# A change to a kernel

A Trainium2 kernel in Tile for eight cores. Each change is traced through the code before it is run; then its result is given, and at the end why.

## The inputs

From the reference program:

~~~python
kernel_name = 'mk_conv_preact_d2_conv_nchw512_e6a6fe'
~~~

The reference program's inputs, by name, type and shape, before any split over the cores:

~~~text
x: bfloat16 [16, 512, 64, 64]
L0_conv_K_w: bfloat16 [49, 512]
L0_conv_K_b: bfloat16 [49]
L0_conv_conv0_w: bfloat16 [512, 512]
L0_conv_conv0_b: bfloat16 [512]
L0_conv_ln_w: bfloat16 [512, 7, 7]
L0_conv_ln_b: bfloat16 [512, 7, 7]
L0_conv_conv1_w: bfloat16 [512, 512]
L0_conv_conv1_b: bfloat16 [512]
L1_conv_WA: bfloat16 [128, 512]
L1_conv_bA: bfloat16 [128]
L1_conv_WB: bfloat16 [128, 512]
L1_conv_bB: bfloat16 [128]
L1_conv_WV: bfloat16 [128, 512]
L1_conv_bV: bfloat16 [128]
L1_conv_WR: bfloat16 [512, 128]
L1_conv_bR: bfloat16 [512]
~~~

## The kernel

This version passes the check below.

~~~python
import numpy as np
from concourse import bass, mybir
from concourse.replica_groups import get_cc_xor_peer_info
F32 = mybir.dt.float32
BF = mybir.dt.bfloat16
ALU = mybir.AluOpType
ACTF = mybir.ActivationFunctionType
AX = mybir.AxisListType
N_CORES = 8
NB = 2
CB = 4
HW = 4096
KK = 49
def input_shard_spec():
    return {"x": (("core_a", "core_b", "hbm"), None, None, None)}
def bc(ap, *shape):
    return ap.to_broadcast(list(shape))
def kernel(tc, ins, outs):
    nc = tc.nc
    out = outs[0].rearrange("b (k p) h w -> b k p (h w)", p=128)
    xin = ins["x"].rearrange("b (k p) h w -> b k p (h w)", p=128)
    eye_np = np.eye(128, dtype=np.float32)
    grp_np = np.kron(np.eye(8), np.ones((16, 16))).astype(np.float32) / 16.0
    m8_np = np.tile(np.eye(8, dtype=np.float32), (16, 1))
    eye_d = nc.inline_tensor(eye_np, name="eyec")
    grp_d = nc.inline_tensor(grp_np, name="grpc")
    m8_d = nc.inline_tensor(m8_np, name="m8c")
    from contextlib import ExitStack
    with ExitStack() as es:
        cst = es.enter_context(tc.sbuf_pool(name="cst", bufs=1))
        big = es.enter_context(tc.sbuf_pool(name="big", bufs=1))
        wrk = es.enter_context(tc.sbuf_pool(name="wrk", bufs=2))
        ps = es.enter_context(tc.psum_pool(name="ps", bufs=1))
        dram = es.enter_context(tc.tile_pool(name="dram", bufs=1, space=bass.MemoryType.DRAM))
        es.enter_context(nc.allow_non_contiguous_dma(reason="small weight loads"))
        land = dram.tile([7, NB, CB, 128, HW], BF, name="land")
        cc = es.enter_context(tc.collective(replica_groups=[list(range(8))], shared_outs=[land[:]], sems=NB * CB))
        def ptile(shape, dt, tag, bufs):
            return ps.tile(shape, dt, name=tag, tag=tag, bufs=bufs)
        eye = cst.tile([128, 128], BF, name="eye")
        eyef = cst.tile([128, 128], F32, name="eyef")
        grp = cst.tile([128, 128], F32, name="grp")
        m8 = cst.tile([128, 8], F32, name="m8")
        grpn = cst.tile([128, 128], F32, name="grpn")
        zero = cst.tile([128, 1], BF, name="zero")
        nc.vector.memset(zero[:], 0.0)
        onesf = cst.tile([128, 128], F32, name="onesf")
        onesb = cst.tile([128, 128], BF, name="onesb")
        allf = cst.tile([128, 128], F32, name="allf")
        xs_t = [big.tile([128, CB, HW], BF, name=f"x{b}") for b in range(NB)]
        nc.sync.dma_start(out=eyef[:], in_=eye_d[:, :])
        for k in range(CB):
            nc.sync.dma_start(out=xs_t[0][:, k, :], in_=xin[0, k])
        st_a = big.tile([128, HW], BF, name="st_a", tag="cvn")
        st_b = big.tile([128, 8 * 7 * 64], BF, name="st_b", tag="D", bufs=3)
        kw_n = st_b[:KK, 0:512]
        w_n = [st_a[:, 2048 * i:2048 * (i + 1)].rearrange("p (o c) -> p o c", c=512) for i in range(2)]
        wabv_n = st_b[:, 512:2048].rearrange("p (i c) -> p i c", c=512)
        wr_n = st_b[:, 2048:2560].rearrange("p (o c) -> p o c", c=128)
        nc.scalar.dma_start(out=grp[:], in_=grp_d[:, :])
        nc.scalar.dma_start(out=kw_n, in_=ins["L0_conv_K_w"][:, :])
        nc.scalar.dma_start(out=m8[:], in_=m8_d[:, :])
        for i, wn in enumerate(("L0_conv_conv0_w", "L0_conv_conv1_w")):
            nc.scalar.dma_start(out=w_n[i], in_=ins[wn].rearrange("(o p) c -> p o c", p=128))
        def colvec(name):
            t = cst.tile([128, 4], BF, name=name + "_b")
            nc.scalar.dma_start(out=t[:], in_=ins[name][:].rearrange("(k p) -> p k", p=128))
            f = cst.tile([128, 4], F32, name=name + "_f")
            nc.vector.tensor_copy(f[:], t[:])
            return f
        b0 = colvec("L0_conv_conv0_b")
        b1 = colvec("L0_conv_conv1_b")
        bR = colvec("L1_conv_bR")
        lnw = cst.tile([128, 4, KK], BF, name="lnw")
        lnb = cst.tile([128, 4, KK], BF, name="lnb")
        nc.scalar.dma_start(out=lnw[:], in_=ins["L0_conv_ln_w"].rearrange("(k p) i j -> p k (i j)", p=128))
        nc.scalar.dma_start(out=lnb[:], in_=ins["L0_conv_ln_b"].rearrange("(k p) i j -> p k (i j)", p=128))
        babv = cst.tile([1, 384], BF, name="babv")
        for i, n in enumerate(("L1_conv_bA", "L1_conv_bB", "L1_conv_bV")):
            nc.scalar.dma_start(out=babv[:, i * 128:(i + 1) * 128], in_=ins[n][:].rearrange("(a m) -> a m", a=1))
        for i, wn in enumerate(("L1_conv_WA", "L1_conv_WB", "L1_conv_WV")):
            nc.scalar.dma_start(out=wabv_n[:, i], in_=ins[wn][:, :])
        nc.scalar.dma_start(out=wr_n, in_=ins["L1_conv_WR"].rearrange("(o p) c -> p o c", p=128))
        for k in range(CB):
            nc.sync.dma_start(out=xs_t[1][:, k, :], in_=xin[1, k])
        nc.vector.tensor_scalar(grpn[:], grp[:], 1.0 / HW, None, ALU.mult)
        nc.vector.tensor_copy(eye[:], eyef[:])
        nc.vector.memset(onesf[:], 1.0)
        epst = cst.tile([128, 1], F32, name="epst")
        nc.vector.memset(epst[:], 1e-5)
        nc.vector.memset(onesb[:], 1.0)
        nc.vector.memset(allf[:], 1.0 / 128.0)
        def transposed(nat, rows, cols, dst_slice):
            nblk = (cols + 127) // 128
            t = ptile([128, 4, 128], BF, "tp", 2)
            for j in range(nblk):
                nc.tensor.transpose(t[:, j, :rows], nat[:, j * 128:(j + 1) * 128], eye[:rows, :rows])
            nc.scalar.copy(dst_slice, t[:, :nblk, :rows])
        kwT = cst.tile([128, 4, KK], BF, name="kwT")
        w0T = cst.tile([128, 4, 512], BF, name="w0T")
        w1T = cst.tile([128, 4, 512], BF, name="w1T")
        wabvT = cst.tile([128, 4, 384], BF, name="wabvT")
        wrT = cst.tile([128, 512], BF, name="wrT")
        transposed(kw_n, KK, 512, kwT[:])
        def late_weights():
            for i, dst in enumerate((w0T, w1T)):
                for o in range(4):
                    transposed(w_n[i][:, o], 128, 512, dst[:, :, o * 128:(o + 1) * 128])
            for i in range(3):
                transposed(wabv_n[:, i], 128, 512, wabvT[:, :, i * 128:(i + 1) * 128])
            for o in range(4):
                transposed(wr_n[:, o], 128, 128, wrT[:, o * 128:(o + 1) * 128].rearrange("p (a f) -> p a f", a=1))
        def finish_stats(t2, n, gmat, m_out, r_out, tagp):
            pst = ptile([128, 2, n], F32, "lg", 3)
            nc.tensor.matmul(pst[:].rearrange("p a n -> p (a n)"), gmat, t2.rearrange("p a n -> p (a n)"), start=True, stop=True)
            nc.vector.tensor_copy(m_out, pst[:, 0])
            var = wrk.tile([128, n], F32, name=tagp + "var")
            nc.vector.tensor_tensor(var[:], m_out, m_out, ALU.mult)
            nc.vector.tensor_tensor(var[:], pst[:, 1], var[:], ALU.subtract)
            nc.vector.tensor_scalar(var[:], var[:], 0.0, None, ALU.max)
            nc.scalar.activation(var[:], var[:], ACTF.Ln, bias=epst[:])
            nc.scalar.activation(r_out, var[:], ACTF.Exp, scale=-0.5)
        def moments(t2, j, mv):
            nc.vector.tensor_copy(t2[:, 0, j:j + 1], mv[:, 0:1])
            nc.vector.scalar_tensor_tensor(t2[:, 1, j:j + 1], mv[:, 0:1], mv[:, 0:1], mv[:, 1:2], ALU.mult, ALU.add)
        zrow = cst.tile([1, 98], BF, name="zrow")
        nc.vector.memset(zrow[:], 0.0)
        def front(b, S):
            x = xs_t[b]
            m4 = wrk.tile([128, CB], F32, name="m4")
            r4 = wrk.tile([128, CB], F32, name="r4")
            kws = wrk.tile([128, CB, KK], BF, name="kws")
            t2 = wrk.tile([128, 2, CB], F32, name="s1t2")
            for k in range(CB):
                st = wrk.tile([128, 8, 6], F32, name="s1st")
                for j in range(8):
                    nc.vector.bn_stats(st[:, j, :], x[:, k, j * 512:(j + 1) * 512])
                    if j % 4 == 3:
                        yield
                mv = wrk.tile([128, 2], F32, name="s1mv")
                nc.vector.bn_aggr(mv[:], st[:].rearrange("p a b -> p (a b)"))
                moments(t2, k, mv)
            finish_stats(t2[:], CB, grp[:], m4[:], r4[:], "s1")
            for k in range(CB):
                nc.vector.tensor_scalar(kws[:, k, :], kwT[:, k, :], r4[:, k:k + 1], None, ALU.mult)
            L = big.tile([128, 32, KK], F32, name="L", tag="L")
            for jj in range(4):
                pk = ptile([128, 8, KK], F32, "lg", 3)
                for j in range(8):
                    n0 = (jj * 8 + j) * 128
                    for k in range(CB):
                        nc.tensor.matmul(pk[:, j, :], x[:, k, n0:n0 + 128], kws[:, k, :], start=k == 0, stop=k == 3)
                nc.scalar.copy(L[:, jj * 8:(jj + 1) * 8, :], pk[:])
                yield
            m1 = wrk.tile([128, KK], F32, name="m1")
            nc.vector.tensor_reduce(m1[:], L[:].rearrange("p j k -> p k j"), AX.X, ALU.max)
            pm = ptile([KK, 128], F32, "lg", 3)
            nc.tensor.transpose(pm[:], m1[:], eyef[:])
            m49 = wrk.tile([KK, 1], F32, name="m49")
            nc.vector.tensor_reduce(m49[:], pm[:], AX.X, ALU.max)
            dm = wrk.tile([KK, KK], F32, name="dm")
            nc.vector.tensor_scalar(dm[:], eyef[:KK, :KK], m49[:], None, ALU.mult)
            pb = ptile([128, KK], F32, "lg", 3)
            nc.tensor.matmul(pb[:], onesf[:KK, :], dm[:], start=True, stop=True)
            mb = wrk.tile([128, KK], F32, name="mb")
            nc.vector.tensor_copy(mb[:], pb[:])
            nc.vector.tensor_tensor(L[:], L[:], bc(mb[:].rearrange("p (a k) -> p a k", a=1), 128, 32, KK), ALU.subtract)
            P = wrk.tile([128, 32, KK], BF, name="P", bufs=1)
            nc.scalar.activation(P[:], L[:], ACTF.Exp)
            yield
            acc = ptile([128, 5, KK], F32, "acc", 1)
            xTs = {}
            def trans(jj):
                tp = ptile([128, 2, 512], BF, "tp", 2)
                for j in range(2):
                    n0 = (jj * 2 + j) * 128
                    for k in range(CB):
                        nc.tensor.transpose(tp[:, j, k * 128:(k + 1) * 128], x[:, k, n0:n0 + 128], eye[:])
                if b == 0:
                    if jj % 8 == 0:
                        xTs["h"] = big.tile([128, 8, 2, 512], BF, name="xTw", tag="xs", bufs=2)
                    xT = xTs["h"][:, jj % 8]
                else:
                    xT = wrk.tile([128, 2, 512], BF, name="xT", tag="xT", bufs=2)[:]
                nc.scalar.copy(xT, tp[:])
                return xT
            xT_l = [trans(jj) for jj in range(16)] if b == 0 else None
            for jj in range(16):
                xT = xT_l[jj] if b == 0 else trans(jj)
                for j in range(2):
                    jt = jj * 2 + j
                    for k in range(CB):
                        nc.tensor.matmul(acc[:, k, :], xT[:, j, k * 128:(k + 1) * 128], P[:, jt, :],
                                         start=jt == 0 and k == 0, stop=jt == 31, skip_group_check=True)
                    nc.tensor.matmul(acc[:, 4, :], onesb[:], P[:, jt, :], start=False, stop=jt == 31,
                                     skip_group_check=True)
                yield
            if b == 0:
                late_weights()
            rs = wrk.tile([128, KK], F32, name="rs")
            nc.vector.reciprocal(rs[:], acc[:, 4, :])
            fm = wrk.tile([128, CB, KK], F32, name="fm", bufs=1)
            nc.vector.tensor_tensor(fm[:], acc[:, :4, :], bc(rs[:].rearrange("p (a k) -> p a k", a=1), 128, CB, KK), ALU.mult)
            f = wrk.tile([128, CB, KK], BF, name="f", bufs=1)
            for k in range(CB):
                nc.vector.tensor_scalar(f[:, k, :], fm[:, k, :], m4[:, k:k + 1], r4[:, k:k + 1], ALU.subtract, ALU.mult)
            ph = ptile([128, CB, KK], F32, "lg", 3)
            for o in range(CB):
                for k in range(CB):
                    nc.tensor.matmul(ph[:, o, :], w0T[:, k, o * 128:(o + 1) * 128], f[:, k, :], start=k == 0, stop=k == 3)
            yield
            h = wrk.tile([128, CB, KK], F32, name="h", bufs=1)
            nc.vector.tensor_tensor(h[:], ph[:], bc(b0[:].rearrange("p (k a) -> p k a", a=1), 128, CB, KK), ALU.add)
            st = wrk.tile([128, 6], F32, name="lst")
            nc.vector.bn_stats(st[:], h[:].rearrange("p a b -> p (a b)"))
            mv = wrk.tile([128, 2], F32, name="lmv")
            nc.vector.bn_aggr(mv[:], st[:])
            t2 = wrk.tile([128, 2, 1], F32, name="lt2")
            moments(t2, 0, mv)
            g = wrk.tile([128, 1], F32, name="lgm")
            r = wrk.tile([128, 1], F32, name="lgr")
            finish_stats(t2[:], 1, allf[:], g[:], r[:], "l")
            nc.vector.tensor_scalar(h[:], h[:], g[:, 0:1], r[:], ALU.subtract, ALU.mult)
            nc.vector.tensor_tensor(h[:], h[:], lnw[:], ALU.mult)
            nc.vector.tensor_tensor(h[:], h[:], lnb[:], ALU.add)
            hr = wrk.tile([128, CB, KK], BF, name="hr", bufs=1)
            nc.vector.tensor_scalar(hr[:], h[:], 0.0, None, ALU.max)
            yield
            pg = ptile([128, CB, KK], F32, "lg", 3)
            for o in range(CB):
                for k in range(CB):
                    nc.tensor.matmul(pg[:, o, :], w1T[:, k, o * 128:(o + 1) * 128], hr[:, k, :], start=k == 0, stop=k == 3)
            yield
            G = wrk.tile([128, CB, 7, 14], BF, name="G", bufs=1)
            nc.vector.memset(G[:, :, :, 0:7], 0.0)
            gf = wrk.tile([128, CB, KK], F32, name="gf", bufs=1)
            nc.vector.tensor_tensor(gf[:], pg[:], bc(b1[:].rearrange("p (k a) -> p k a", a=1), 128, CB, KK), ALU.add)
            for dy in range(7):
                nc.vector.tensor_tensor(G[:, :, :, 13 - dy], gf[:, :, 7 * dy:7 * dy + 7],
                                        bc(r4[:].rearrange("p (k a) -> p k a", a=1), 128, CB, 7), ALU.mult)
            gt = dram.tile([8 * 64 * 98 + 98], BF, name="gtaps", bufs=2)
            gtv = gt[:8 * 64 * 98].rearrange("(c k g t) -> c k g t", c=8, k=CB, g=16)
            for k in range(CB):
                nc.sync.dma_start(out=gtv[:, k], in_=G[:, k].rearrange("p w t -> p (w t)"))
            nc.sync.dma_start(out=gt[8 * 64 * 98:].rearrange("(p f) -> p f", p=1), in_=zrow[:])
            cy = wrk.tile([128, CB], F32, name="cy")
            nc.vector.tensor_reduce(cy[:], G[:].rearrange("p k a w -> p k (a w)"), AX.X, ALU.add)
            nc.vector.scalar_tensor_tensor(cy[:], cy[:], -1.0, m4[:], ALU.mult, ALU.mult)
            GS = big.tile([128, 64 * 98], BF, name="GS", tag="L")
            for s in range(14):
                o0 = 13 - s
                nc.sync.dma_start(out=GS[8 * s:8 * s + 8, :],
                                  in_=gt[o0:o0 + 8 * 64 * 98].rearrange("(c f) -> c f", c=8))
            S.update(x=x, m4=m4, cy=cy, GS=GS)
            yield
        PW = 68
        NR = 9
        PL = NR * PW
        RUN = 8 * PW + 4
        def conv(b, S):
            x, m4, cy, GS = S["x"], S["m4"], S["cy"], S["GS"]
            ysum, yss = S["ysum"], S["yss"]
            def load(k):
                xp = big.tile([128, 8, NR, PW], BF, name="xp", tag="xp", bufs=2)
                xr = x[:, k, :].rearrange("p (j e w) -> p e j w", e=8, w=64)
                nc.vector.tensor_copy(xp[:, 3:8, 0:8, 4:], xr[:, 0:5])
                nc.vector.tensor_copy(xp[:, 0:3, 1:9, 4:], xr[:, 5:8])
                mk = m4[:, k:k + 1]
                for dst in (xp[:, :, :, 0:4], xp[:, 0:3, 0, 4:], xp[:, 3:8, 8, 4:]):
                    zb = bc(zero[:].rearrange("p (a b) -> p a b", a=1) if len(dst.shape) == 3
                            else zero[:].rearrange("p (a b c) -> p a b c", a=1, b=1), *dst.shape)
                    nc.vector.tensor_scalar(dst, zb, mk, None, ALU.add)
                xpf = xp[:].rearrange("p a r w -> p (a r w)")
                xs = big.tile([128, 16 * RUN + 8], BF, name="xs", tag="xs", bufs=2)
                for s in range(14):
                    o0 = (s % 8) * PL + (s // 8) * PW
                    nc.sync.dma_start(out=xs[8 * s:8 * s + 8, :16 * RUN], in_=xpf[:, o0:o0 + RUN])
                return xs
            def taps(k, hh):
                D = big.tile([128, 8 * 7, 8, 8], BF, name="D", tag="D", bufs=3)
                src = GS[:112, (k * 16 + hh * 8) * 98:(k * 16 + hh * 8 + 8) * 98].rearrange("p (a t) -> p a t", t=14)[:, :, 0:8]
                for c in range(8):
                    nc.vector.tensor_scalar(D[:112, :, c, :], src, m8[:112, c:c + 1], None, ALU.mult)
                return D
            xs_n = load(0)
            Dn = taps(0, 0)
            for k in range(CB):
                xs = xs_n
                cvn = big.tile([128, HW], BF, name="cvn", tag="cvn")
                for G2 in range(8):
                    if G2 % 4 == 0:
                        D = Dn
                        nk, nh = (k, 1) if G2 == 0 else (k + 1, 0)
                        if nk < CB:
                            Dn = taps(nk, nh)
                    if G2 == 1 and k + 1 < CB:
                        xs_n = load(k + 1)
                    pc = ptile([128, 512], F32, "cv", 2)
                    for w in range(7):
                        for t in range(2):
                            g = 2 * G2 + t
                            st = g * RUN + w + 1
                            nc.tensor.matmul(
                                pc[64 * t:64 * t + 64, :],
                                D[:112, (g % 8) * 7 + w].rearrange("p c u -> p (c u)"),
                                xs[:112, st:st + 8 * PW].rearrange("p (r w) -> p r w", w=PW)[:, :, :64],
                                start=w == 0, stop=w == 6, tile_position=(0, 64 * t), skip_group_check=True)
                    stg = wrk.tile([128, 512], BF, name="stg", bufs=3)
                    nc.scalar.copy(stg[:], pc[:])
                    for t in range(2):
                        g = 2 * G2 + t
                        nc.sync.dma_start(out=cvn[g:128:16, :], in_=stg[64 * t:64 * t + 64, :])
                    yield
                xv = x[:, k, :].rearrange("p (r u w) -> p u r w", u=8, w=64)
                cv = cvn[:].rearrange("p (u r w) -> p u r w", u=8, w=64)
                for i in range(8):
                    nc.vector.scalar_tensor_tensor(xv[:, i], cv[:, i], cy[:, k:k + 1], xv[:, i], ALU.add, ALU.add,
                                                   accum_out=ysum[:, k, i:i + 1])
                for i in range(4):
                    junk = wrk.tile([128, 1024], BF, name="junk", bufs=1)
                    nc.scalar.activation(junk[:], x[:, k, i * 1024:(i + 1) * 1024], ACTF.Square,
                                         accum_out=yss[:, k, i:i + 1])
        def back(b, S):
            y, ysum, yss = S["x"], S["ysum"], S["yss"]
            ws = wrk.tile([128, CB, 384], BF, name="ws", bufs=1)
            nm = wrk.tile([128, CB], BF, name="nm")
            t2 = wrk.tile([128, 2, CB], F32, name="s2t2")
            nc.vector.tensor_reduce(t2[:, 0], ysum[:], AX.X, ALU.add)
            nc.vector.tensor_reduce(t2[:, 1], yss[:], AX.X, ALU.add)
            m = wrk.tile([128, CB], F32, name="s2m")
            r = wrk.tile([128, CB], F32, name="s2r")
            finish_stats(t2[:], CB, grpn[:], m[:], r[:], "s2")
            nc.vector.tensor_scalar(nm[:], m[:], -1.0, None, ALU.mult)
            for k in range(CB):
                nc.vector.tensor_scalar(ws[:, k, :], wabvT[:, k, :], r[:, k:k + 1], None, ALU.mult)
            pbr = ptile([1, 384], F32, "lg", 3)
            for k in range(CB):
                nc.tensor.matmul(pbr[:], nm[:, k:k + 1], ws[:, k, :], start=k == 0, stop=k == 3)
            brow = wrk.tile([1, 384], BF, name="brow", bufs=1)
            nc.vector.tensor_tensor(brow[:], pbr[:], babv[:], ALU.add)
            yield
            V = big.tile([128, HW], BF, name="V", tag="xp", bufs=2)
            pgd = ptile([128, 128], F32, "acc", 1)
            for jj in range(8):
                vn = wrk.tile([128, 4, 128], BF, name="vn")
                for j in range(4):
                    jt = jj * 4 + j
                    n0 = jt * 128
                    pq = ptile([128, 3, 128], F32, "lg", 3)
                    pqf = pq[:].rearrange("p a b -> p (a b)")
                    for k in range(CB):
                        nc.tensor.matmul(pqf, y[:, k, n0:n0 + 128], ws[:, k, :], start=k == 0, stop=False)
                    nc.tensor.matmul(pqf, onesb[0:1, :], brow[:], start=False, stop=True)
                    nmx = wrk.tile([128, 2], F32, name="nmx", bufs=4)
                    nc.vector.tensor_reduce(nmx[:], pq[:, 1:3, :], AX.X, ALU.max, negate=True)
                    eb = wrk.tile([128, 2, 128], BF, name="eb", bufs=4)
                    sm = wrk.tile([128, 2], F32, name="sm", bufs=4)
                    for t in range(2):
                        nc.scalar.activation(eb[:, t, :], pq[:, 1 + t, :], ACTF.Exp, bias=nmx[:, t:t + 1],
                                             accum_out=sm[:, t:t + 1])
                    rsm = wrk.tile([128, 2], F32, name="rsm", bufs=4)
                    nc.vector.reciprocal(rsm[:], sm[:])
                    a = wrk.tile([128, 128], BF, name="a", bufs=4)
                    nc.vector.tensor_scalar(a[:], pq[:, 0, :], rsm[:, 0:1], None, ALU.mult)
                    nc.vector.tensor_scalar(vn[:, j, :], eb[:, 1, :], rsm[:, 1:2], None, ALU.mult)
                    nc.tensor.matmul(pgd[:], a[:], eb[:, 0, :], start=jt == 0, stop=jt == 31)
                    if j < 3:
                        yield
                tv = ptile([128, 4, 128], BF, "tp", 2)
                for j in range(4):
                    nc.tensor.transpose(tv[:, j, :], vn[:, j, :], eye[:])
                nc.scalar.copy(V[:, jj * 512:(jj + 1) * 512], tv[:].rearrange("p a b -> p (a b)"))
                yield
            gd = wrk.tile([128, 128], BF, name="gd", bufs=1)
            nc.vector.tensor_copy(gd[:], pgd[:])
            pm = ptile([128, 512], F32, "lg", 3)
            nc.tensor.matmul(pm[:], gd[:], wrT[:], start=True, stop=True)
            m2T = wrk.tile([128, 512], BF, name="m2T", bufs=1)
            nc.vector.tensor_copy(m2T[:], pm[:])
            for k in range(CB):
                for j in range(8):
                    po = ptile([128, 512], F32, "lg", 3)
                    nc.tensor.matmul(po[:], m2T[:, k * 128:(k + 1) * 128], V[:, j * 512:(j + 1) * 512], start=True, stop=True)
                    sl = y[:, k, j * 512:(j + 1) * 512]
                    nc.vector.scalar_tensor_tensor(sl, po[:], bR[:, k:k + 1], sl, ALU.add, ALU.add)
                    if j == 7:
                        ship(b, k, y)
                    yield
        def ship(b, k, y):
            slot = cc.sems[b * CB + k]
            for arm in tc.SwitchCoreId([mybir.EngineType.Pool], n=128):
                r = arm.logical % 8
                if r == 0:
                    base = arm.logical
                    inc = sum(bin(get_cc_xor_peer_info(base + q, q).peer_dma_mask).count("1") for q in range(1, 8))
                    nc.gpsimd.dma_start(out=out[b, k], in_=y[:, k, :])
                    if b == 0 and k == 0:
                        cc.wait_entry_barrier(synchronizes=[])
                    cc.wait_inc(slot, inc, acquire=[land[:, b, k]])
                    for q in range(1, 8):
                        for i in range(4):
                            nc.gpsimd.dma_start(out=out[2 * q + b, k, 32 * i:32 * i + 32], in_=land[q - 1, b, k, 32 * i:32 * i + 32])
                else:
                    pi = get_cc_xor_peer_info(arm.logical, r)
                    cc.remote_dma(land[r - 1, b, k], y[:, k, :], remote_sem=slot, pid=pi.peer_pid,
                                  routing_id=pi.peer_routing_id, dma_engine_mask=pi.peer_dma_mask)
        def drain(g):
            for _ in g:
                pass
        def weave(main, aux, every):
            for i, _ in enumerate(main):
                if i % every == every - 1:
                    next(aux, None)
        SS = [{}, {}]
        for b in range(NB):
            SS[b]["ysum"] = wrk.tile([128, CB, 8], F32, name="ysum")
            SS[b]["yss"] = wrk.tile([128, CB, 4], F32, name="yss")
        drain(front(0, SS[0]))
        f1 = front(1, SS[1])
        weave(conv(0, SS[0]), f1, 1)
        drain(f1)
        c1 = conv(1, SS[1])
        weave(back(0, SS[0]), c1, 4)
        drain(c1)
        drain(back(1, SS[1]))
~~~

## The check

Each version is built for the chip and then run in the instruction-level simulator with its race detector on. The run must end, and the outputs must be finite and agree with the reference within bounds. A version can fail by a data race, a semaphore race, a deadlock, NaN or inf, wrong values, a read of memory that it has not written, or a refusal by the build. The simulator fills memory that was never written with NaN and refuses most reads of bytes that still belong to an earlier tile. Tile gives a tile its slot at its first write; tiles of one tag take their slots in the order in which the code first writes them, while other ready work may be reordered; a deadlock over slots is found when the kernel is built.

## Change 1, to the kernel above

~~~diff
--- before.py
+++ after.py
@@ -143,7 +143,7 @@
             finish_stats(t2[:], CB, grp[:], m4[:], r4[:], "s1")
             for k in range(CB):
                 nc.vector.tensor_scalar(kws[:, k, :], kwT[:, k, :], r4[:, k:k + 1], None, ALU.mult)
-            L = big.tile([128, 32, KK], F32, name="L", tag="L")
+            L = big.tile([128, 32, KK], F32, name="L", tag="xp", bufs=2)
             for jj in range(4):
                 pk = ptile([128, 8, KK], F32, "lg", 3)
                 for j in range(8):
@@ -246,7 +246,7 @@
             cy = wrk.tile([128, CB], F32, name="cy")
             nc.vector.tensor_reduce(cy[:], G[:].rearrange("p k a w -> p k (a w)"), AX.X, ALU.add)
             nc.vector.scalar_tensor_tensor(cy[:], cy[:], -1.0, m4[:], ALU.mult, ALU.mult)
-            GS = big.tile([128, 64 * 98], BF, name="GS", tag="L")
+            GS = big.tile([128, 64 * 98], BF, name="GS")
             for s in range(14):
                 o0 = 13 - s
                 nc.sync.dma_start(out=GS[8 * s:8 * s + 8, :],
@@ -415,6 +415,8 @@
         for b in range(NB):
             SS[b]["ysum"] = wrk.tile([128, CB, 8], F32, name="ysum")
             SS[b]["yss"] = wrk.tile([128, CB, 4], F32, name="yss")
+        ET = mybir.EngineType
+        es.enter_context(tc.manual_schedule(engines={ET.PE, ET.Activation, ET.DVE, ET.SP}))
         drain(front(0, SS[0]))
         f1 = front(1, SS[1])
         weave(conv(0, SS[0]), f1, 1)
~~~

### Trace

1. The diff, hunk by hunk.
 - `L` moves from tag "L" (pool `big`, bufs=1) to tag "xp" with bufs=2, joining `xp` and `V`.
 - `GS` loses `tag="L"` and takes its own name as its tag, with the pool's bufs=1.
 - `tc.manual_schedule(engines={ET.PE, ET.Activation, ET.DVE, ET.SP})` is entered after all setup and before `front(0)`. Pool is not in the set. No operand, shape or semaphore line changes.

2. Space. Old tag "L" was max(32·49·4 = 6272, 64·98·2 = 12544) = 12544 bytes. New tag "GS" is 12544. Tag "xp" is max(8·9·68·2 = 9792, V 8192, L 6272) = 9792, times 2 as before. The total is unchanged.

3. What does a fixed program order demand? If the four engines keep the written order, a tile's first write should not need a slot whose holder is still accessed by a later line that can end up queued behind that write. The old tags would have broken this: `L` of front(1) would wait for `GS` of b=0 while later `taps` still read it. The new tags need the same test.

4. Yields of `front`: 8 (bn_stats) + 4 (L) + 1 (P) + 16 (acc) + 1 (ph) + 1 (hr) + 1 (pg) + 1 (after GS) = 33. `conv` yields 4·8 = 32. With `weave(conv(0), f1, 1)`, step n of f1 follows yield n of conv.

5. Tag "xp", first trips.
 - L0 takes one slot. Its last read is `nc.scalar.activation(P[:], L[:], ACTF.Exp)` in front(0).
 - xp0 takes the second slot, and its readers are the 14 `dma_start` lines of `load(0)`.
 - xp1 comes at k=0, G2=1, with L0 already past its readers.
 - L1 is first written at f1 step 9, after conv yield 9 (k=1, G2=0). It needs xp0's slot, whose DMAs stand earlier.
 - xp2 comes at k=1, G2=1, before yield 10 and while L1 lives. It needs xp1's slot, whose DMAs stand earlier.
 - L1's last read is in step 13, after conv yield 13.
 - xp3 comes at k=2, G2=1, before yield 18. Every possible holder is finished by then.

6. Tag "xp", later trips. `weave(back(0), c1, 4)` starts c1 after back's yield 4, so xp of conv(1) k=0 precedes V, which is first written after j=3. V then stays until the final `po` matmuls. Can load(1) to load(3) pass with one slot? Each needs only the previous xp, whose readers are 14 earlier DMAs. The V of back(1) comes after back(0) and c1 are drained.

7. Tag "GS". GS0's last read is `taps(3,1)` at k=3, G2=0, before conv yield 25. GS1 is first written in f1's 33rd step, inside `drain(f1)`. One buffer is enough, and the reads all stand earlier.

8. The other tags under written order.
 - "D" (3): st_b's reads end in `late_weights()`. D(1,0) may take its slot, and D(1,1) at k=1, G2=0 takes that of D(0,0), whose matmuls are written.
 - "cvn" (1): the readers of trip k stand before the next trip's first DMA.
 - "xs" (2): the two `xTw` tiles are consumed in front(0). load(k+1) at G2=1 needs the slot of trip k-1, whose matmuls are complete in text.
 - "xT" (2): each `trans(jj)` is followed by its own matmuls.

9. PSUM. "lg" 3, "tp" 2, "cv" 2 and "acc" 1 make 8 banks. `acc` of front(1) is read into `rs` and `fm` before `pgd` exists. `pk`, `pq` and `po` each have their readers before the fourth successor. Under the Trainium skill, a same-bank access by two engines must be ordered; the dependencies that order them come from tile accesses, which the hunks leave in place.

10. Could fixing the order remove a wait? Issue order does not replace completion for DMA, as the Trainium skill warns. The xs DMAs still read xp as tracked accesses, so reuse of that slot by L1 still depends on their completion. L1 is written in full by four `nc.scalar.copy` lines before `tensor_reduce` reads it, so stale xp bytes are never read.

11. Pool. `ship` runs on Pool, outside the set, and depends on final y writes in earlier lines. No later line on the four engines writes y[:, k]. The cross-core waits written in the kernel are confined to Pool and unchanged. The definition of `manual_schedule` is not printed, so nothing is concluded from its internals.

12. Weighing. No backward slot dependency appears in any tag, and the space is equal. The riskiest new access is L1's first write into xp0's slot, closed by `load(0)`'s DMAs standing before it; the next xp2 fits xp1's slot. The forecast is a pass, with the residual risk in the unprinted scheduling call.

Verdict before the run: it passes the check (chance of passing: 83 in 100).

### Result

The version passed the check.

## Why change 1 passed

A near version deadlocked:

~~~text
concourse.bass_interp.DeadlockException: Deadlock detected!
Tile L_1251 (needed by I-1285, InstTensorCopy from kernel.py::153) is waiting for a slot of tag 'L' (without tag= or offset=, a tile's tag is its name) of pool 'big' (bufs=1); all of that tag's slots are held by GS_900.
Tile cv_1413 (needed by I-1414, InstMatmult from kernel.py::303) is waiting for a slot of tag 'cv' (without tag= or offset=, a tile's tag is its name) of pool 'ps' (bufs=2); all of that tag's slots are held by cv_1307, cv_1360.
If the tiles on a line above must be live at the same time, raise bufs= for their tag or give some of them another tag.
[cut]
~~~

From that version to this one:

~~~diff
--- before.py
+++ after.py
@@ -144,5 +144,5 @@
             for k in range(CB):
                 nc.vector.tensor_scalar(kws[:, k, :], kwT[:, k, :], r4[:, k:k + 1], None, ALU.mult)
-            L = big.tile([128, 32, KK], F32, name="L", tag="L")
+            L = big.tile([128, 32, KK], F32, name="L", tag="xp", bufs=2)
             for jj in range(4):
                 pk = ptile([128, 8, KK], F32, "lg", 3)
@@ -247,5 +247,5 @@
             nc.vector.tensor_reduce(cy[:], G[:].rearrange("p k a w -> p k (a w)"), AX.X, ALU.add)
             nc.vector.scalar_tensor_tensor(cy[:], cy[:], -1.0, m4[:], ALU.mult, ALU.mult)
-            GS = big.tile([128, 64 * 98], BF, name="GS", tag="L")
+            GS = big.tile([128, 64 * 98], BF, name="GS")
             for s in range(14):
                 o0 = 13 - s
~~~

The riskiest spot is front(1)'s `nc.scalar.copy(L[:, jj * 8:(jj + 1) * 8, :], pk[:])`. The weave puts it after conv(0)'s ninth yield, while `taps` still has to read b=0's `GS` up to `taps(3, 1)`, written before yield 25.

With `L` in `tag="xp", bufs=2` and `GS` in its own tag, the copy needs only xp0's slot. That slot's 14 `dma_start` readers in `load(0)` stand earlier. xp2 then takes xp1's slot, and L1's last read, `nc.scalar.activation(P[:], L[:], ACTF.Exp)`, comes after yield 13, before xp3.

The near version gives both tiles `tag="L"` with one slot. Its message says L_1251 waits for a slot held by GS_900. The likely cycle: the stuck copy stands ahead of `nc.scalar.copy(stg[:], pc[:])` on the ordered Activation queue, so cv_1307 and cv_1360 are not freed, cv_1413 gets no slot, and the convolution never reaches GS's last reads.

The kernel before the change shared that tag safely because other ready work could be reordered past the waiting copy.

The rule, from the message and the code: in a fixed order, a slot's holder should have no access written after the new tile's first write, because that access can end up queued behind the write that waits for it.

On a chip. No chip run of this version is shown, and a pass in the simulator leaves that open.

The trace in hindsight. The forecast was right. Steps 3 and 5 decided it: step 3 names the `L`/`GS` wait that the near version's message reports, and step 5, with step 6 for the later trips, shows that each "xp" slot a new tile needs is finished with in written order. Step 9's bound "before the fourth successor" is true but one too weak: "lg" has three slots, so the third successor takes the slot; the readers of `pk`, `pq` and `po` stand before even the next "lg" tile of their loop. The recounts hold: 33 and 32 yields, first write of L1 in step 9, 12544, 9792 and 6272 bytes, eight banks. Step 11 left open the unprinted `manual_schedule`; the pass settles that this call accepts the written order for these four engines.

To carry over. When engines are put on a manual schedule, check each shared pool tag in written order: with its bufs, the slot that a tile's first write needs should have no access written later that can end up queued behind that write, woven generators included.
